# A change to a kernel

A Trainium2 kernel in raw Bass. Each change is traced through the code before it is run; then its result is given, and at the end why.

## The inputs

From the reference program:

~~~python
kernel_name = 'mk_adj_preln_d1_adj_r2_369c6d'
~~~

The reference program's inputs, by name, type and shape:

~~~text
x: float32 [64, 128, 128]
adj: float32 [64, 128, 128]
L0_gnn_w_se: float32 [3, 128]
L0_gnn_b_se: float32 [3]
L0_gnn_conv1_w: float32 [128, 128, 1]
L0_gnn_bn1_g: float32 [128]
L0_gnn_bn1_b: float32 [128]
L0_gnn_bn1_m: float32 [128]
L0_gnn_bn1_v: float32 [128]
L0_gnn_conv2_w: float32 [128, 128, 17]
L0_gnn_bn2_g: float32 [128]
L0_gnn_bn2_b: float32 [128]
L0_gnn_bn2_m: float32 [128]
L0_gnn_bn2_v: float32 [128]
L0_gnn_w_msg: float32 [128, 128]
L0_gnn_b_msg: float32 [128]
L0_gnn_w_ih: float32 [384, 256]
L0_gnn_b_ih: float32 [384]
L0_gnn_w_hh: float32 [384, 128]
L0_gnn_b_hh: float32 [384]
~~~

## The kernel

This version passes the check below. Parts that the changes do not touch are left out, as marked.

~~~python
from contextlib import ExitStack
import concourse.bass as bass
from concourse import mybir
F32 = mybir.dt.float32
F32R = mybir.dt.float32r
ALU = mybir.AluOpType
ACT = mybir.ActivationFunctionType
P = 128
NB = 64
GB = 8
NG = NB // GB
GW = GB * P
NCH = 2
# ... lines 14 to 43 left out
def gnn_kernel(nc, x_first, x_nm, x_t, adj_t, w_in, w_conv, w_gate, par_in, row_in, bias_in, ln_rows, out):
    ctx = ExitStack()
    with ctx:
# ... lines 47 to 62 left out
        xin = sb("xin", [P, GB, P])
# ... lines 64 to 69 left out
        hf = [sb(f"hf{i}", [P, GW]) for i in range(2)]
        h_hi = [sb(f"h_hi{i}", [P, GW], F32R) for i in range(2)]
# ... lines 72 to 107 left out
        x_landed, xh_landed, wa_landed, w2a_landed, w2b_landed, wg_landed, par_landed, row_landed, bias_landed, mask_landed = (
            sem("x_landed"), sem("xh_landed"), sem("wa_landed"), sem("w2a_landed"), sem("w2b_landed"),
            sem("wg_landed"), sem("par_landed"), sem("row_landed"), sem("bias_landed"), sem("mask_landed"))
        xt_landed = [sem(f"xt_landed{i}") for i in range(3)]
        rows_stored, col_landed = sem("rows_stored"), sem("col_landed")
# ... lines 113 to 117 left out
        row_split, sums_ready, wt_hi_ready, wt_lo_ready = (
            sem("row_split"), sem("sums_ready"), sem("wt_hi_ready"), sem("wt_lo_ready"))
        stats_ready, mv_ready, vpe_ready, scale_ready, rstd_ready, hn_ready, centred, h_hi_ready = (
            sem("stats_ready"), sem("mv_ready"), sem("vpe_ready"), sem("scale_ready"), sem("rstd_ready"),
            sem("hn_ready"), sem("centred"), sem("h_hi_ready"))
        half_stats, mv_first, vpe_first, rstd_first, hn_first, h_hi_first = (
            sem("half_stats"), sem("mv_first"), sem("vpe_first"), sem("rstd_first"), sem("hn_first"), sem("h_hi_first"))
        ht_ps, hf_ready, hg_ready, h_lo_ready = (
            sem("ht_ps"), sem("hf_ready"), sem("hg_ready"), sem("h_lo_ready"))
# ... lines 127 to 130 left out
        conv2_ps, mbs_ready, mb_ready, y_ready, xc_hi_ready, xc_lo_ready = (
            sem("conv2_ps"), sem("mbs_ready"), sem("mb_ready"), sem("y_ready"), sem("xc_hi_ready"),
            sem("xc_lo_ready"))
        msg_ps, raw_ready, s_ready, msg_ready, s_steps, slots_ready, rows_ps, rows_ready = (
            sem("msg_ps"), sem("raw_ready"), sem("s_ready"), sem("msg_ready"), sem("s_steps"), sem("slots_ready"), sem("rows_ps"),
# ... lines 136 to 140 left out
        ghn_ps, r_ps, gin_ps, z_ps, ghn_ready, r_ready, z_ready = (
            sem("ghn_ps"), sem("r_ps"), sem("gin_ps"), sem("z_ps"), sem("ghn_ready"), sem("r_ready"),
            sem("z_ready"))
        rg_ready, v_ready, cand_ready, diff_ready, sum_ready, zd_ready, out_ready = (
            sem("rg_ready"), sem("v_ready"), sem("cand_ready"), sem("diff_ready"), sem("sum_ready"),
            sem("zd_ready"), sem("out_ready"))
        BY_MATMUL = 1
        def every(first, count, step=2):
            return slice(first, first + step * (count - 1) + 1, step)
        def bank(i):
            return ps[:, i, :]
        def cols(c):
            return slice(c * CW, (c + 1) * CW)
        LAST = NCH * (NG - 1) + 1
        PART_BANKS = ((3, 4, 5, 6), (3, 4, 5, 6), (0, 1, 2, 7))
        PART_COLS = (slice(0, CW), slice(CW, CW + QW), slice(CW + QW, GW))
# ... lines 157 to 167 left out
        LOTS = [
# ... lines 169 to 182 left out
        LOT_OF_SUB = [3, 4, 5, 6, 7, 8, 9, 10, 11]
        LOT_OF_GATES = len(LOTS)
# ... lines 185 to 199 left out
            engine.wait_ge(s_steps, base + 4)
            engine.tensor_tensor(sq[:], sq[:], ssq[:, :, 2], ALU.add).then_inc(s_steps, 1)
            halves = right[:, :, 0:12].rearrange("p b (r h k) -> p b r h k", r=2, h=2)
            hi = left[:, :, 0:6].rearrange("p b (r k) -> p b r k", k=3)
            lo = left[:, :, 6:12].rearrange("p b (r k) -> p b r k", k=3)
            engine.wait_ge(s_steps, base + 5)
            engine.tensor_scalar(sq[:], sq[:], -0.5, None, ALU.mult).then_inc(s_steps, 1)
            engine.tensor_copy(halves[:, :, :, 0, :], hi.bitcast(F32)).then_inc(s_steps, 1)
            engine.wait_ge(s_steps, base + 7)
            engine.tensor_copy(left[:, :, 12], sq[:]).then_inc(s_steps, 1)
            engine.tensor_copy(halves[:, :, :, 1, :], lo.bitcast(F32)).then_inc(s_steps, 1)
            engine.wait_ge(s_steps, base + 9)
            engine.tensor_tensor(left[:, :, 13], sq[:], left[:, :, 12], ALU.subtract).then_inc(s_steps, 1)
            engine.wait_ge(s_steps, base + 10)
            engine.tensor_copy(right[:, :, 14:16], left[:, :, 12:14].bitcast(F32)).then_inc(slots_ready, 1)
# ... lines 215 to 222 stand in the diff
            sp.dma_start(wg, w_gate).then_inc(wg_landed, 16)
# ... lines 224 to 251 stand in the diff
                sp.dma_start(out[g - 1, :, cols(0)], ob[0]).then_inc(out_stored[0], 16)
                if g + 2 < NG:
                    sp.wait_ge(sum_ready, NCH * g)
                    sp.dma_start(xts[(g + 2) % 3][:], x_t[g + 2]).then_inc(xt_landed[(g + 2) % 3], 16)
                sp.wait_ge(out_ready, NCH * (g - 1) + 2)
                sp.dma_start(out[g - 1, :, cols(1)], ob[1]).then_inc(out_stored[1], 16)
                if g + 1 < NG:
                    sp.wait_ge(a_ready, NCH * (g + 1))
# ... lines 260 to 266 stand in the diff
                sp.wait_ge(out_ready, LAST + p)
                sp.dma_start(out[NG - 1, :, PART_COLS[p]], part_of(ob, p)).then_inc(out_stored[min(p, 1)], 16)
            sp.wait_ge(out_stored[0], 16 * NG)
            sp.wait_ge(out_stored[1], 16 * (NG + 1))
        @block.gpsimd
        def _(pool):
            pool.memset(ident[:], 0.0).then_inc(pool_set, 1)
            pool.memset(neg_half[:], -0.5).then_inc(pool_set, 1)
            pool.memset(par[:, HALVES:HALVES + 1], 0.5).then_inc(half_set, 1)
            pool.wait_ge(pool_set, 2)
            pool.affine_select(out=ident[:], in_=ident[:], compare_op=ALU.not_equal, fill=1.0, base=0,
                               pattern=[[-1, P]], channel_multiplier=1).then_inc(ident_ready, 1)
            pool.memset(row[:].bitcast(F32), 0.0).then_inc(row_ready, 1)
            pool.memset(ones[:].bitcast(F32), 0.0).then_inc(row_ready, 1)
            pool.wait_ge(row_ready, 2)
            pool.memset(ones[0:1, :].bitcast(F32), 1.0).then_inc(row_ready, 1)
            pool.memset(ones[32:33, :].bitcast(F32), 1.0).then_inc(row_ready, 1)
            pool.wait_ge(row_ready, 4)
            pool.memset(slots[:].bitcast(F32), 0.0).then_inc(pool_set, 1)
            pool.wait_ge(pool_set, 3)
# ... lines 287 to 301 stand in the diff
            def affine_power():
                pool.wait_ge(par_landed, 16)
                pool.tensor_scalar(two(V1), two(V1), EPS, None, ALU.add).then_inc(pool_par, 1)
                pool.wait_ge(pool_par, 1)
                pool.tensor_tensor(two(SC1), two(V1), neg_half[:, 0:2], ALU.pow).then_inc(pool_par, 1)
            def affine():
                pool.wait_ge(pool_par, 2)
                pool.tensor_tensor(two(SC1), two(SC1), two(G1), ALU.mult).then_inc(pool_par, 1)
                pool.wait_ge(pool_par, 3)
                pool.tensor_tensor(two(C1B), two(M1), two(SC1), ALU.mult).then_inc(pool_par, 1)
                pool.wait_ge(pool_par, 4)
                pool.tensor_tensor(two(C1B), two(B1), two(C1B), ALU.subtract).then_inc(pool_par, 1)
                pool.tensor_tensor(two(HR), two(BIR), two(BHR), ALU.add).then_inc(pool_par, 1)
                pool.wait_ge(pool_par, 6)
                pool.tensor_scalar(two(HR), two(HR), 0.5, None, ALU.mult).then_inc(pool_par, 1)
                pool.tensor_scalar(par[:, HN:HN + 1], par[:, BHN:BHN + 1], 0.5, None,
                                   ALU.mult).then_inc(pool_par, 1)
            pool.wait_ge(pool_set, 5)
            affine_power()
            ln_scale_first(0)
            ln_scale_first(1)
            affine()
            pool.wait_ge(row_split, 2)
            pool.wait_ge(row_landed, 32)
            pool.wait_ge(row_ready, 4)
# ... lines 327 to 338 stand in the diff
            act.dma_start(par[:, 0:NPAR], par_in).then_inc(par_landed, 16)
            act.dma_start(row_raw[0:1, :], row_in).then_inc(row_landed, 16)
            act.dma_start(row_raw[32:33, :], row_in).then_inc(row_landed, 16)
            def lot_high(n):
                source, first, count = LOTS[n]
                if n == 0:
                    act.wait_ge(wa_landed, 16)
                elif n == 1:
                    act.wait_ge(w2b_landed, 16)
                elif n == 2:
                    act.wait_ge(sums_ready, 3)
                elif n == 5:
                    act.wait_ge(sums_ready, 4)
                elif n == 6:
                    act.wait_ge(w2a_landed, 16)
                elif n == 8:
                    act.wait_ge(sums_ready, 5)
# ... lines 356 to 365 stand in the diff
            def h_rows_first():
                for c, src in ((0, 6), (1, 3)):
                    act.wait_ge(ht_ps, c + 1)
                    act.activation(h_hi[0][:, cols(c)], bank(src), ACT.Relu).then_inc(h_hi_first, 1)
            def hf_rows_first():
# ... lines 371 to 378 stand in the diff
                act.wait_ge(hf_ready, NCH * g + c + 1)
                upto(act, z_ps, NCH * (g - 2) + c + 1)
                act.activation(h_hi[g % 2][:, cols(c)], hf[g % 2][:, cols(c)], ACT.Copy).then_inc(h_hi_ready, 1)
            def graphs_of(g, c):
                act.wait_ge(msg_ps, g)
# ... lines 384 to 395 stand in the diff
                    upto(act, u_ready, g)
                    upto(act, v_lob_ready, 2 * g)
                act.activation(cp[:, 4 + c * HALF:4 + (c + 1) * HALF, :],
                               bank(src).rearrange("p (n b) -> p n b", b=GB), ACT.Relu,
                               bias=par[:, C1B:C1B + 1], scale=par[:, SC1:SC1 + 1]).then_inc(c_ready, 1)
            def v_high_b(g, part):
                if part == 0:
                    act.wait_ge(c_ready, NCH * g + NCH)
                    upto(act, conv2_ps, 9 * g)
                    act.activation(v_hi[:, 0, 1:1 + VN, :], cp[:, every(3, VN, 4), :],
                                   ACT.Copy).then_inc(v_hib_ready, 1)
                    return
                act.wait_ge(vtb_ready, 2 * g + 2)
                act.activation(v_hi[:, 1:3, 1:1 + VN, :], vtb[:], ACT.Copy).then_inc(v_hib_ready, 1)
            def v_high_u(g, part):
# ... lines 411 to 420 left out
            def m_shared(g, i):
# ... lines 422 to 424 left out
                else:
                    upto(act, y_ready, 7 * g)
                bias = dict(bias=par[:, C2B:C2B + 1]) if i == 0 else {}
                act.activation(mbs[i][:], ps[:, 0, 0:QW], ACT.Identity, scale=par[:, SC2:SC2 + 1],
                               **bias).then_inc(mbs_ready, 1)
            def messages(g, first=0):
                act.wait_ge(msg_ps, g + 1)
# ... lines 432 to 437 left out
                act.activation(msg[:, 0:6, :].rearrange("p (k b) d -> p k b d", b=3), both[:, 0:2, :, 0:P],
                               ACT.Relu).then_inc(msg_ready, 1)
                act.activation(msg[:, 6:8, :], both[:, 2, 0:2, 0:P], ACT.Relu).then_inc(msg_ready, 1)
            def raw_messages(g):
                act.wait_ge(raw_ready, 2 * (g - BY_MATMUL))
                act.activation(msg[:, 0:8, :], msg[:, 0:8, :], ACT.Relu).then_inc(msg_ready, 2)
            def factor_rows(g):
                act.wait_ge(rows_ps, g + 1)
                upto(act, dist_ps, g)
                act.activation(rows[:], bank(7).rearrange("p (k n) -> p k n", n=P), ACT.Copy).then_inc(rows_ready, 1)
# ... lines 448 to 453 left out
            def n_high(g, c, src):
                act.wait_ge(nmp_ps, NCH * g + c + 1)
                upto(act, z_ps, NCH * g)
                act.activation(n_hi[:, :, 4 * c:4 * c + 4], bank(src).rearrange("p (b n) -> p n b", n=P),
                               ACT.Copy).then_inc(n_hi_ready, 1)
            def xc_high(g):
                act.wait_ge(y_ready, 7 * g + 7)
                for c in range(NCH):
                    act.activation(xc_hi[:, cols(c)], y[:, cols(c)], ACT.Relu).then_inc(xc_hi_ready, 1)
            def ghn_rows(g, c):
                act.wait_ge(ghn_ps, NCH * g + c + 1)
                upto(act, out_ready, NCH * (g - 1) + c + 1)
                act.activation(gn[c][:], bank(3), ACT.Identity, bias=par[:, HN:HN + 1],
                               scale=0.5).then_inc(ghn_ready, 1)
            def reset_rows(g, c):
                act.wait_ge(r_ps, NCH * g + c + 1)
                upto(act, rg_ready, NCH * (g - 1) + c + 1)
                act.activation(gr[c], bank(4), ACT.Tanh, bias=par[:, HR:HR + 1], scale=0.5).then_inc(r_ready, 1)
            def update_rows(g, c):
                act.wait_ge(z_ps, NCH * g + c + 1)
                upto(act, zd_ready, NCH * (g - 1) + c + 1)
                act.activation(gz[c], bank(6), ACT.Tanh, bias=par[:, HZ:HZ + 1], scale=0.5).then_inc(z_ready, 1)
# ... lines 476 to 484 left out
            def part_update(p):
                act.wait_ge(z_ps, LAST + p)
                act.activation(part_of(gz, p), part_bank(p, 3), ACT.Tanh, bias=par[:, HZ:HZ + 1],
                               scale=0.5).then_inc(z_ready, 1)
                act.wait_ge(diff_ready, LAST - 1)
                act.wait_ge(z_ready, LAST + p)
                act.activation(hf[0][:, PART_COLS[p]], part_of(gz, p), ACT.Identity, bias=par[:, HALVES:HALVES + 1],
                               scale=-0.5).then_inc(stay_ready, 1)
            def part_candidate(p):
                act.wait_ge(v_ready, LAST + p)
                act.activation(part_of(gn, p), part_of(gn, p), ACT.Tanh,
                               bias=par[:, BIN:BIN + 1]).then_inc(cand_ready, 1)
            def candidate(g, c):
                act.wait_ge(v_ready, NCH * g + c + 1)
                act.activation(gn[c][:], gn[c][:], ACT.Tanh, bias=par[:, BIN:BIN + 1]).then_inc(cand_ready, 1)
            act.wait_ge(row_landed, 32)
            act.wait_ge(row_ready, 2)
# ... lines 502 to 508 stand in the diff
            act.wait_ge(pads_set, 2)
            conv1_rows(0, 0, 0)
            conv1_rows(0, 1, 7)
            lot_high(2)
            act.wait_ge(pads_set, 6)
            v_high_b(0, 0)
            hf_rows_first()
# ... lines 516 to 523 stand in the diff
            for n in range(6, 11):
                lot_high(n)
            v_high_u(0, 1)
            messages(0, 3)
            m_shared(0, 1)
            lot_high(11)
            factor_rows(0)
            lot_high(12)
            exponent(0)
            m_shared(0, 2)
            n_high(0, 0, 5)
            n_high(0, 1, 7)
            act.wait_ge(pool_par, 8)
# ... lines 537 to 549 stand in the diff
            v_high_b(1, 0)
            v_high_b(1, 1)
            messages(1)
            v_high_u(1, 0)
            v_high_u(1, 1)
            reset_rows(0, 1)
            for g in range(1, NG):
                ahead = g + 1 < NG
                update_rows(g - 1, 1)
                candidate(g - 1, 1)
                if g == 1:
                    m_shared(g, 0)
                    factor_rows(g)
                else:
                    factor_rows(g)
# ... lines 565 to 567 left out
                if ahead:
                    h_high(g + 1, 0)
                    h_high(g + 1, 1)
                    graphs_of(g + 1, 0)
                n_high(g, 0, 5)
                if ahead:
                    graphs_of(g + 1, 1)
# ... lines 575 to 592 left out
            act.wait_ge(half_set, 1)
            part_reset(0)
            part_update(0)
            part_ghn(1)
            part_candidate(0)
            part_ghn(2)
            part_update(1)
            part_update(2)
            part_reset(1)
            part_reset(2)
            part_candidate(1)
            part_candidate(2)
        @block.vector
        def _(dve):
            def stats_of(g, j):
# ... lines 608 to 633 stand in the diff
                dve.wait_ge(x_landed, 16 * (g + 1))
                for j in range(GB):
                    last = stats_of(g, j)
                last.then_inc(stats_ready, 1)
            def lot_low(n):
                source, first, count = LOTS[n]
                dve.wait_ge(wt_hi_ready, n + 1)
# ... lines 641 to 650 stand in the diff
            def some_moments(tiles):
                for j in range(tiles.start, tiles.stop):
                    last = dve.bn_aggr(mv[:, j, :], stats[:, j, :])
                last.then_inc(mv_first, 1)
            def ln_first(step, tiles):
                dve.wait_ge(mv_first, step + 1)
                dve.tensor_scalar(vpe[:, tiles], mv[:, tiles, 1], EPS, None, ALU.add).then_inc(vpe_first, 1)
            def offset(tiles):
                dve.scalar_tensor_tensor(out=nmr[:, tiles], in0=mv[:, tiles, 0], scalar=-1.0, in1=rstd[:, tiles],
                                         op0=ALU.mult, op1=ALU.mult).then_inc(rstd_ready, 1)
            def hn_rows_first(tiles):
                for j in range(tiles.start, tiles.stop):
                    last = dve.tensor_scalar(hn[:, j, :], xin[:, j, :], mv[:, j, 0:1], rstd[:, j:j + 1],
                                             ALU.subtract, ALU.mult)
                last.then_inc(hn_first, 1)
            def h_low_first(c, src):
                dve.wait_ge(h_hi_first, c + 1)
                dve.scalar_tensor_tensor(out=h_lo[0][:, cols(c)], in0=bank(src), scalar=0.0,
                                         in1=h_hi[0][:, cols(c)], op0=ALU.max,
# ... lines 670 to 708 left out
            def join_b(g, t):
                if t == 0:
                    dve.wait_ge(mbs_ready, 3 * g + 1)
                    upto(dve, y_ready, 7 * (g - 1) + 1)
# ... lines 713 to 716 left out
            def add_h(g):
# ... lines 718 to 720 left out
                dve.tensor_tensor(y[:].rearrange("p (j s b) -> p j s b", s=2, b=GB),
                                  hf[g % 2][:].rearrange("p (j s b) -> p j s b", s=2, b=GB),
                                  mb[:].rearrange("p l t b -> p (l t) b").unsqueeze(2).broadcast_to(
                                      [P, HALF, 2, GB]), ALU.add).then_inc(y_ready, 1)
            def y_at(s):
                return y[:].rearrange("p (l t s b) -> p l t s b", t=2, s=2, b=GB)[:, :, :, s, :]
            def add_shared(g, s):
                dve.wait_ge(mbs_ready, 3 * g + 2 + s)
                dve.wait_ge(y_ready, 7 * g + 1)
                dve.tensor_tensor(y_at(s), y_at(s),
                                  mbs[1 + s][:].rearrange("p (l b) -> p l b", b=GB).unsqueeze(2).broadcast_to(
                                      [P, QUART, 2, GB]), ALU.add).then_inc(y_ready, 1)
            def join_y(g, s, t):
                dve.wait_ge(conv2_ps, 9 * g + 3 * (1 + s) + 2 + t)
                dve.wait_ge(y_ready, 7 * g + 2 + 3 * s)
                at = y_at(s)[:, :, t, :]
                dve.scalar_tensor_tensor(out=at, in0=quarter(1 + t), scalar=par[:, SC2:SC2 + 1], in1=at,
                                         op0=ALU.mult, op1=ALU.add).then_inc(y_ready, 1)
            def xc_low(g, c):
                dve.wait_ge(xc_hi_ready, NCH * g + c + 1)
                upto(dve, z_ps, NCH * (g - 1) + c + 1)
                dve.scalar_tensor_tensor(out=xc_lo[:, cols(c)], in0=y[:, cols(c)], scalar=0.0, in1=xc_hi[:, cols(c)],
                                         op0=ALU.max, op1=ALU.subtract).then_inc(xc_lo_ready, 1)
            def raw_messages(g):
                dve.wait_ge(msg_ps, g + 1)
# ... lines 746 to 761 left out
            def masked(g, c):
                dve.wait_ge(e_ready, g + 1)
                dve.wait_ge(mask_landed, 16 * (g + 1))
                bs = slice(4 * c, 4 * c + 4)
                dve.tensor_tensor(aff[:, bs, :], aff[:, bs, :], mask[:, bs, :], ALU.mult).then_inc(a_ready, 1)
            def n_low(g, c, src):
                dve.wait_ge(n_hi_ready, NCH * g + c + 1)
                upto(dve, z_ps, NCH * g)
                bs = slice(4 * c, 4 * c + 4)
                dve.tensor_tensor(n_lo[:, :, bs], bank(src).rearrange("p (b n) -> p n b", n=P), n_hi[:, :, bs],
                                  ALU.subtract).then_inc(n_lo_ready, 1)
            def reset(g, c):
# ... lines 774 to 779 left out
                dve.tensor_tensor(gn[c][:], bank(5), gn[c][:], ALU.add).then_inc(v_ready, 1)
            def update(g, c):
                dve.wait_ge(cand_ready, NCH * g + c + 1)
                dve.tensor_tensor(gd[c], hf[g % 2][:, cols(c)], gn[c][:], ALU.subtract).then_inc(diff_ready, 1)
                dve.wait_ge(xt_landed[g % 3], 16 * (g // 3 + 1))
                dve.tensor_tensor(gn[c][:], gn[c][:], xts[g % 3][:, cols(c)], ALU.add).then_inc(sum_ready, 1)
                dve.wait_ge(z_ready, NCH * g + c + 1)
                dve.wait_ge(diff_ready, NCH * g + c + 1)
# ... lines 788 to 803 left out
            def part_hold(p):
                dve.wait_ge(z_ready, LAST + p)
                dve.scalar_tensor_tensor(out=part_of(gd, p), in0=part_of(gz, p), scalar=1.0,
                                         in1=hf[1][:, PART_COLS[p]], op0=ALU.add, op1=ALU.mult).then_inc(zd_ready, 1)
# ... lines 808 to 812 left out
            def part_keep(p):
                dve.wait_ge(cand_ready, LAST + p)
                dve.wait_ge(stay_ready, p + 1)
                dve.tensor_tensor(part_of(gn, p), part_of(gn, p), hf[0][:, PART_COLS[p]],
# ... lines 817 to 828 left out
            dve.wait_ge(xh_landed, 16)
# ... lines 830 to 833 left out
            some_moments(slice(0, 4))
            ln_first(0, slice(0, 4))
            dve.wait_ge(x_landed, 16)
            for j in range(4, GB):
                last = stats_of(0, j)
            last.then_inc(stats_ready, 1)
            dve.wait_ge(stats_ready, 1)
            some_moments(slice(4, GB))
            ln_first(1, slice(4, GB))
            dve.wait_ge(rstd_first, 1)
            hn_rows_first(slice(0, 4))
            dve.wait_ge(rstd_first, 2)
            offset(slice(6, GB))
            hn_rows_first(slice(4, 6))
# ... lines 848 to 871 left out
            lot_low(5)
            v_low_u(0, 0)
            join_b(0, 0)
            lot_low(6)
            level2_u(0)
            v_low_u(0, 1)
            join_b(0, 1)
            lot_low(7)
            v_low_u(0, 2)
            lot_low(8)
            distances(dve, 0)
            lot_low(9)
            add_h(0)
            add_shared(0, 0)
            join_y(0, 0, 0)
# ... lines 887 to 892 stand in the diff
            add_shared(0, 1)
            lot_low(12)
            n_low(0, 0, 5)
# ... lines 896 to 915 stand in the diff
            level2_b(1, 1)
            level1(1)
            v_low_b(1, 0)
            v_low_b(1, 1)
            level2_u(1)
            for part in range(3):
                v_low_u(1, part)
            reset(0, 1)
            for g in range(1, NG):
                ahead = g + 1 < NG
                if g == 1:
                    join_b(g, 0)
                    join_b(g, 1)
                    add_h(g)
# ... lines 930 to 937 left out
                if ahead:
                    ln_apply(g + 1, 0)
                    ln_apply(g + 1, 1)
# ... lines 941 to 944 left out
                if ahead:
                    h_low(g + 1, 0)
# ... lines 947 to 949 left out
                if ahead:
                    h_low(g + 1, 1)
# ... lines 952 to 956 left out
                if g + 2 < NG:
                    moments(g + 2)
# ... lines 959 to 979 left out
            part_hold(2)
            part_hold_x(1)
            part_hold_x(2)
            part_scaled(1)
            part_scaled(2)
            part_sum(1)
            part_sum(2)
            part_keep(1)
            part_out(1)
            part_keep(2)
            part_out(2)
        @block.tensor
        def _(pe):
            def three(dst, blk, hi, lo, start, stop):
# ... lines 994 to 1013 stand in the diff
            def conv1(g, c, dst):
                pe.wait_ge(h_lo_ready, NCH * g + c + 1)
                if c == 0:
                    if g == 1:
                        pe.wait_ge(y_ready, 7)
                    else:
                        upto(pe, mbs_ready, 3 * g)
                else:
                    upto(pe, n_lo_ready, NCH * g)
                three(bank(dst), CONV1, h_hi[g % 2][:, cols(c)], h_lo[g % 2][:, cols(c)], True,
                      True).then_inc(conv1_ps, 1)
            def messages(g, first=0):
                pe.wait_ge(c_ready, NCH * g + 1)
                pe.wait_ge(hg_ready, NCH * g + NCH)
                upto(pe, y_ready, 7 * g)
# ... lines 1029 to 1038 left out
                last.then_inc(msg_ps, 1)
            def factor_transposes(g):
                pe.wait_ge(slots_ready, g + 1)
                pe.wait_ge(c_ready, NCH * g + NCH)
                for k in range(4):
                    side, q = k % 2, k // 2
                    src = slots[:, side, 4 * q:4 * q + 4, :].rearrange("p b s -> p (b s)").bitcast(F32)
                    last = pe.transpose(ps[:, 7, k * P:(k + 1) * P], src, ident[:])
                last.then_inc(rows_ps, 1)
            def distance(g):
# ... lines 1049 to 1053 left out
                for q in range(2):
                    for i in range(4):
                        rs = slice(SLOT * i, SLOT * i + KD)
# ... lines 1057 to 1059 left out
            def gather(g, c, dst):
# ... lines 1061 to 1063 left out
                for i in range(4):
                    b = 4 * c + i
                    last = pe.matmul(ps[:, dst, i * P:(i + 1) * P], msg[:, b, :], aff[:, b, :], start=True, stop=True)
                last.then_inc(nmp_ps, 1)
            def sub_conv(g, q):
                i, v = q // 3, q % 3
                if g == 0:
                    pe.wait_ge(wt_lo_ready, LOT_OF_SUB[q])
                if i == 0:
                    if v == 0 and g == 0:
                        pe.wait_ge(c_ready, 1)
                    elif v == 0 and g <= BY_MATMUL:
                        pe.wait_ge(msg_ready, 2 * g + 2)
                    elif v == 0:
# ... lines 1078 to 1080 left out
                else:
                    if v == 0:
                        pe.wait_ge(v_lou_ready, 3 * g + (3 if i == 2 else 1))
                        pe.wait_ge(mbs_ready, 3 * g + i)
                    elif i == 1:
# ... lines 1086 to 1088 left out
                    else:
                        pe.wait_ge(y_ready, 7 * g + 2 + v)
                dst = quarter(v)
                taps = SUBS[q]
                for k, blk in enumerate(taps):
                    last = three(dst, blk, v_hi[:, q, k:k + QUART, :], v_lo[:, q, k:k + QUART, :], k == 0,
                                 k == len(taps) - 1)
                last.then_inc(conv2_ps, 1)
            def gates_h(g, c, ahead):
                h = (h_hi[g % 2][:, cols(c)], h_lo[g % 2][:, cols(c)])
                if c == 0:
                    pe.wait_ge(e_ready, g + 1)
                    if g == 0:
                        pe.wait_ge(wt_lo_ready, LOT_OF_GATES - 1)
                else:
                    pe.wait_ge(ghn_ready, NCH * g + 1)
                three(bank(3), HH(N), *h, True, True).then_inc(ghn_ps, 1)
                if c:
                    pe.wait_ge(r_ready, NCH * g + 1)
                three(bank(4), HH(R), *h, True, False)
                if c:
                    pe.wait_ge(z_ready, NCH * g + 1)
                three(bank(6), HH(Z), *h, True, False)
            def gates_n(g, c):
                nm = [n[:, c * HALF:(c + 1) * HALF, :] for n in (n_hi, n_lo)]
                if c == 0:
                    pe.wait_ge(n_lo_ready, NCH * g + NCH)
                    if g == 0:
                        pe.wait_ge(wt_lo_ready, LOT_OF_GATES)
                three(bank(4), IH(R, 1), *nm, False, False)
                if c:
                    pe.wait_ge(v_ready, NCH * g + 1)
                three(bank(5), IH(N, 1), *nm, True, False)
                three(bank(6), IH(Z, 1), *nm, False, False)
            def gates_xc(g, c):
                xc = (xc_hi[:, cols(c)], xc_lo[:, cols(c)])
                pe.wait_ge(xc_lo_ready, NCH * g + c + 1)
                three(bank(4), IH(R, 0), *xc, False, True).then_inc(r_ps, 1)
                if g < NG - 1:
                    three(bank(5), IH(N, 0), *xc, False, True).then_inc(gin_ps, 1)
                    three(bank(6), IH(Z, 0), *xc, False, True).then_inc(z_ps, 1)
                else:
                    three(bank(6), IH(Z, 0), *xc, False, True).then_inc(z_ps, 1)
                    three(bank(5), IH(N, 0), *xc, False, True).then_inc(gin_ps, 1)
            def part_n_of_h(p):
                h = (h_hi[1][:, PART_COLS[p]], h_lo[1][:, PART_COLS[p]])
                if p == 1:
                    pe.wait_ge(ghn_ready, LAST)
                else:
                    pe.wait_ge(mbs_ready, 3 * NG)
                    pe.wait_ge(y_ready, 7 * NG)
# ... lines 1140 to 1146 left out
            def part_gate(p, gate_no, dst, done):
                h = (h_hi[1][:, PART_COLS[p]], h_lo[1][:, PART_COLS[p]])
                nm, xc = part_inputs(p)
                if p == 1:
                    pe.wait_ge(z_ready if gate_no == Z else r_ready, LAST)
                three(part_bank(p, dst), HH(gate_no), *h, True, False)
                three(part_bank(p, dst), IH(gate_no, 1), *nm, False, False)
                pe.wait_ge(xc_lo_ready, NCH * NG)
                three(part_bank(p, dst), IH(gate_no, 0), *xc, False, True).then_inc(done, 1)
            def part_n(p):
                nm, xc = part_inputs(p)
                if p == 1:
                    pe.wait_ge(v_ready, LAST)
                three(part_bank(p, 2), IH(N, 1), *nm, True, False)
                three(part_bank(p, 2), IH(N, 0), *xc, False, True).then_inc(gin_ps, 1)
            def keep_busy(count):
                for _ in range(count):
                    pe.matmul(bank(4), idle[:, 0:P], idle[:], start=True, stop=True)
# ... lines 1165 to 1173 stand in the diff
            conv1(0, 1, 7)
            keep_busy(5)
            sub_conv(0, 0)
            sub_conv(0, 1)
            sub_conv(0, 2)
            pe.wait_ge(row_split, 3)
            pe.wait_ge(row_ready, 4)
            messages(0, 3)
            sub_conv(0, 3)
            sub_conv(0, 4)
            sub_conv(0, 5)
            factor_transposes(0)
            sub_conv(0, 6)
            distance(0)
            sub_conv(0, 7)
            sub_conv(0, 8)
            gather(0, 0, 5)
            gather(0, 1, 7)
            gates_h(0, 0, True)
# ... lines 1193 to 1200 stand in the diff
            messages(1)
            gates_xc(0, 1)
            for g in range(1, NG):
                ahead = g + 1 < NG
                sub_conv(g, 0)
                if g > 1:
                    factor_transposes(g)
                sub_conv(g, 1)
                if g > 1:
                    distance(g)
                sub_conv(g, 2)
                if g == 1:
                    factor_transposes(g)
                sub_conv(g, 3)
                if g == 1:
# ... lines 1216 to 1234 left out
                else:
                    for p in (1, 2):
                        part_n_of_h(p)
                    for p in (1, 2):
                        part_gate(p, Z, 3, z_ps)
                    for p in (1, 2):
                        part_gate(p, R, 1, r_ps)
                    for p in (1, 2):
                        part_n(p)
def upto(engine, semaphore, count):
    if count > 0:
        engine.wait_ge(semaphore, count)
def kernel(**inputs):
    import numpy as np
    import concourse.bacc as bacc
    from concourse.bass_utils import run_bass_kernel_spmd
    def given(name):
        return np.asarray(inputs["L0_gnn_" + name])
# ... lines 1253 to 1260 stand in the diff
    arrays["w_in"] = np.concatenate(
        [given("conv1_w")[:, :, 0].T, given("w_msg").T, given("w_se").T, none], axis=1)
    arrays["w_conv"] = given("conv2_w").transpose(1, 2, 0)
    w_ih = given("w_ih").reshape(3, P, 2, P).transpose(3, 0, 2, 1).reshape(P, 6, P)
    w_hh = given("w_hh").reshape(3, P, P).transpose(2, 0, 1)
    arrays["w_gate"] = np.concatenate([w_ih, w_hh], axis=1)
    arrays["par_in"] = np.stack(
        [given(n) for n in ("bn1_g", "bn2_g", "bn1_b", "bn2_b", "bn1_m", "bn2_m", "bn1_v", "bn2_v")]
        + list(given("b_ih").reshape(3, P)) + list(given("b_hh").reshape(3, P)), axis=1)
    one = np.concatenate([given("b_msg"), given("b_se"), np.zeros(1, x.dtype)])
    arrays["row_in"] = np.concatenate([one, one, one])[None, :]
    arrays["bias_in"] = np.broadcast_to(one, (P, MW))
    arrays = {k: np.ascontiguousarray(v) for k, v in arrays.items()}
    nc = bacc.Bacc("TRN2", target_bir_lowering=False, num_devices=1)
    args = [nc.dram_tensor(k, v.shape, mybir.dt.from_np(v.dtype), kind="ExternalInput").ap()
            for k, v in arrays.items()]
# ... lines 1277 to 1279 left out
    got = run_bass_kernel_spmd(nc, [arrays], core_ids=[0]).results[0]["out"]
    return np.ascontiguousarray(got.reshape(NG, P, P, GB).transpose(0, 3, 2, 1)).reshape(NB, P, P)
~~~

## The check

Each version is built for the chip and then run in the instruction-level simulator with its race detector on. The run must end, and the outputs must be finite and agree with the reference within bounds. A version can fail by a data race, a semaphore race, a deadlock, NaN or inf, wrong values, a read of memory that it has not written, or a refusal by the build. The simulator fills memory that was never written with NaN and refuses most reads of bytes that still belong to an earlier tile.

## Change 1, to the kernel above

~~~diff
--- before.py
+++ after.py
@@ -215,8 +215,8 @@
         block = ctx.enter_context(nc.Block())
         @block.sync
         def _(sp):
-            sp.dma_start(xin[:, 0:4, :], x_first[0, :, 0:4, :]).then_inc(xh_landed, 16)
-            sp.dma_start(xin[:, 4:8, :], x_first[0, :, 4:8, :]).then_inc(x_landed, 16)
+            sp.dma_start(xin[:, 0:4, :], x_first[:, 0:4, :]).then_inc(xh_landed, 16)
+            sp.dma_start(xin[:, 4:8, :], x_first[:, 4:8, :]).then_inc(x_landed, 16)
             sp.dma_start(w_a[:], w_in).then_inc(wa_landed, 16)
             sp.dma_start(w2[:, 0:8, :], w_conv[:, 0:8, :]).then_inc(w2a_landed, 16)
             sp.dma_start(w2[:, 8:TAPS, :], w_conv[:, 8:TAPS, :]).then_inc(w2b_landed, 16)
@@ -224,28 +224,28 @@
             sp.dma_start(bias[:], bias_in).then_inc(bias_landed, 16)
             sp.dma_start(mask[:], adj_t[0]).then_inc(mask_landed, 16)
             def column_rows(g):
-                sp.wait_ge(scale_ready, g - 1)
-                upto(sp, col_landed, 16 * (g - 2))
+                sp.wait_ge(scale_ready, g)
+                upto(sp, col_landed, 16 * (g - 1))
                 sp.dma_start(ln_rows.rearrange("k (p b) -> p k b", b=GB), scale[:]).then_inc(rows_stored, 16)
-                sp.wait_ge(rows_stored, 16 * (g - 1))
-                sp.wait_ge(wt_lo_ready, LOT_OF_GATES)
-                if g > 2:
+                sp.wait_ge(rows_stored, 16 * g)
+                sp.wait_ge(wt_lo_ready, LOT_OF_SUB[8])
+                if g > 1:
                     sp.wait_ge(hf_ready, NCH * g)
                 sp.dma_start(col_ln, ln_rows.unsqueeze(0).broadcast_to([P, 2, GW])).then_inc(col_landed, 16)
             sp.wait_ge(hn_ready, NCH)
             sp.wait_ge(hn_first, 2)
-            sp.dma_start(xin[:], x_first[1]).then_inc(x_landed, 16)
+            sp.dma_start(xin[:], x_nm[0]).then_inc(x_landed, 16)
             for g in range(2):
                 sp.dma_start(xts[g][:], x_t[g]).then_inc(xt_landed[g], 16)
             sp.wait_ge(a_ready, NCH)
             sp.dma_start(mask[:], adj_t[1]).then_inc(mask_landed, 16)
-            sp.wait_ge(hn_ready, 2 * NCH)
-            sp.wait_ge(hn_first, 3)
-            sp.dma_start(xin[:], x_nm[0]).then_inc(x_landed, 16)
-            sp.wait_ge(ht_ps, 2 * NCH)
+            column_rows(1)
+            sp.wait_ge(stats_ready, 2)
+            sp.dma_start(xin[:], x_nm[1]).then_inc(x_landed, 16)
+            sp.wait_ge(ht_ps, NCH)
             sp.dma_start(xts[2][:], x_t[2]).then_inc(xt_landed[2], 16)
             sp.wait_ge(stats_ready, 3)
-            sp.dma_start(xin[:], x_nm[1]).then_inc(x_landed, 16)
+            sp.dma_start(xin[:], x_nm[2]).then_inc(x_landed, 16)
             column_rows(2)
             for g in range(1, NG):
                 sp.wait_ge(out_ready, NCH * (g - 1) + 1)
@@ -260,7 +260,7 @@
                     sp.dma_start(mask[:], adj_t[g + 1]).then_inc(mask_landed, 16)
                 if g + 3 < NG:
                     sp.wait_ge(stats_ready, g + 3)
-                    sp.dma_start(xin[:], x_nm[g + 1]).then_inc(x_landed, 16)
+                    sp.dma_start(xin[:], x_nm[g + 2]).then_inc(x_landed, 16)
                 if g + 2 < NG:
                     column_rows(g + 2)
             for p in range(3):
@@ -287,15 +287,12 @@
             pool.memset(slots[:, 0, :, 14:16].bitcast(F32), 1.0).then_inc(pool_set, 1)
             pool.memset(slots[:, 1, :, 12:14].bitcast(F32), 1.0).then_inc(pool_set, 1)
             def ln_scale_first(step):
-                tiles = (slice(0, 4), slice(4, GB), slice(0, GB))[step]
+                tiles = (slice(0, 4), slice(4, GB))[step]
                 pool.wait_ge(vpe_first, step + 1)
-                if step == 2:
-                    pool.wait_ge(hn_ready, NCH)
-                    pool.wait_ge(hn_first, 2)
                 pool.tensor_tensor(rstd[:, tiles], vpe[:, tiles], neg_half[:, tiles], ALU.pow).then_inc(rstd_first, 1)
             def ln_scale(g):
-                pool.wait_ge(vpe_ready, 2 * (g - 1))
-                upto(pool, rows_stored, 16 * (g - 2))
+                pool.wait_ge(vpe_ready, 2 * g)
+                upto(pool, rows_stored, 16 * (g - 1))
                 pool.tensor_tensor(scale[:, 1, :], vpe[:], neg_half[:], ALU.pow).then_inc(scale_ready, 1)
             def two(i):
                 return par[:, i:i + 2]
@@ -327,12 +324,12 @@
             pool.wait_ge(pool_par, 8)
             pool.tensor_tensor(row[32:33, :], row_raw[32:33, :], row_hi[32:33, :], ALU.subtract).then_inc(row_split, 1)
             pool.wait_ge(row_split, 3)
-            ln_scale_first(2)
-            pool.wait_ge(rstd_first, 3)
+            ln_scale(1)
+            pool.wait_ge(scale_ready, 1)
             for g in range(1, NG):
                 if g + 1 < NG:
                     ln_scale(g + 1)
-                    pool.wait_ge(scale_ready, g)
+                    pool.wait_ge(scale_ready, g + 1)
                 distances(pool, g)
         @block.scalar
         def _(act):
@@ -356,10 +353,9 @@
                 elif n == 11:
                     act.wait_ge(wg_landed, 16)
                 act.activation(wt_hi[:, first:first + count, :], source, ACT.Copy).then_inc(wt_hi_ready, 1)
-            def ln_rows_first(g):
-                act.wait_ge(rstd_ready, g + 1)
-                upto(act, ht_ps, NCH * g)
-                for j in range(4 if g else 6, GB):
+            def ln_rows_first():
+                act.wait_ge(rstd_ready, 1)
+                for j in range(6, GB):
                     last = act.activation(hn[:, j, :], xin[:, j, :], ACT.Identity, bias=nmr[:, j:j + 1],
                                           scale=rstd[:, j:j + 1])
                 last.then_inc(hn_ready, NCH)
@@ -371,8 +367,7 @@
                 for c, src in ((0, 6), (1, 3)):
                     act.wait_ge(h_lo_ready, c + 1)
                     act.activation(hf[0][:, cols(c)], bank(src), ACT.Relu).then_inc(hf_ready, 1)
-            def by_graphs(g, c, src):
-                upto(act, msg_ps, g)
+            def by_graphs_first(c, src):
                 act.activation(hg[:, :, c * HALF:(c + 1) * HALF], bank(src).rearrange("p (n b) -> p b n", b=GB),
                                ACT.Relu).then_inc(hg_ready, 1)
             def h_high(g, c):
@@ -384,12 +379,6 @@
                 act.activation(hg[:, :, c * HALF:(c + 1) * HALF],
                                hf[g % 2][:, cols(c)].rearrange("p (n b) -> p b n", b=GB),
                                ACT.Copy).then_inc(hg_ready, 1)
-            def h_rows(g, c, src):
-                act.wait_ge(ht_ps, NCH * g + c + 1)
-                upto(act, diff_ready, NCH * (g - 2) + c + 1)
-                upto(act, z_ps, NCH * (g - 2) + c + 1)
-                act.activation(h_hi[g % 2][:, cols(c)], bank(src), ACT.Relu)
-                act.activation(hf[g % 2][:, cols(c)], bank(src), ACT.Relu).then_inc(hf_ready, 1)
             def conv1_rows(g, c, src):
                 act.wait_ge(conv1_ps, NCH * g + c + 1)
                 if c == 0:
@@ -502,7 +491,7 @@
             act.activation(row[0:1, :], row_raw[0:1, :], ACT.Copy).then_inc(row_split, 1)
             act.activation(row_hi[32:33, :], row_raw[32:33, :], ACT.Copy).then_inc(row_split, 1)
             lot_high(0)
-            ln_rows_first(0)
+            ln_rows_first()
             h_rows_first()
             lot_high(1)
             act.wait_ge(pool_par, 5)
@@ -516,8 +505,8 @@
             lot_high(3)
             v_high_b(0, 1)
             lot_high(4)
-            by_graphs(0, 0, 6)
-            by_graphs(0, 1, 3)
+            by_graphs_first(0, 6)
+            by_graphs_first(1, 3)
             lot_high(5)
             v_high_u(0, 0)
             m_shared(0, 0)
@@ -537,13 +526,12 @@
             ghn_rows(0, 0)
             xc_high(0)
             reset_rows(0, 0)
-            ln_rows_first(1)
             update_rows(0, 0)
             candidate(0, 0)
-            h_rows(1, 0, 0)
-            h_rows(1, 1, 1)
-            by_graphs(1, 0, 0)
-            by_graphs(1, 1, 1)
+            h_high(1, 0)
+            h_high(1, 1)
+            graphs_of(1, 0)
+            graphs_of(1, 1)
             conv1_rows(1, 0, 2)
             conv1_rows(1, 1, 7)
             ghn_rows(0, 1)
@@ -608,26 +596,26 @@
                 return dve.bn_stats(stats[:, j, :], xin[:, j, :])
             def moments(g):
                 dve.wait_ge(stats_ready, g + 1)
-                dve.wait_ge(hn_ready, 2 * NCH)
-                dve.wait_ge(hn_first, 3)
-                upto(dve, vpe_ready, 2 * (g - 2))
+                dve.wait_ge(hn_ready, NCH)
+                dve.wait_ge(hn_first, 2)
+                upto(dve, vpe_ready, 2 * (g - 1))
                 for j in range(GB):
                     last = dve.bn_aggr(mv[:, j, :], stats[:, j, :])
                 last.then_inc(mv_ready, 1)
-                dve.wait_ge(mv_ready, g - 1)
-                dve.wait_ge(rstd_first, 3)
-                upto(dve, scale_ready, g - 2)
+                dve.wait_ge(mv_ready, g)
+                dve.wait_ge(rstd_first, 2)
+                upto(dve, scale_ready, g - 1)
                 dve.tensor_scalar(vpe[:], mv[:, :, 1], EPS, None, ALU.add).then_inc(vpe_ready, 1)
-                upto(dve, rows_stored, 16 * (g - 2))
+                upto(dve, rows_stored, 16 * (g - 1))
                 dve.tensor_copy(scale[:, 0, :], mv[:, :, 0]).then_inc(vpe_ready, 1)
             def ln_apply(g, c):
-                dve.wait_ge(col_landed, 16 * (g - 1))
+                dve.wait_ge(col_landed, 16 * g)
                 dve.wait_ge(xt_landed[g % 3], 16 * (g // 3 + 1))
-                dve.wait_ge(diff_ready, NCH * (g - 2) + c + 1)
+                upto(dve, diff_ready, NCH * (g - 2) + c + 1)
                 dst = hf[g % 2][:, cols(c)]
                 dve.tensor_tensor(dst, xts[g % 3][:, cols(c)], col_ln[:, 0, cols(c)],
                                   ALU.subtract).then_inc(centred, 1)
-                dve.wait_ge(centred, NCH * (g - 2) + c + 1)
+                dve.wait_ge(centred, NCH * (g - 1) + c + 1)
                 dve.scalar_tensor_tensor(out=dst, in0=dst, scalar=0.0, in1=col_ln[:, 1, cols(c)], op0=ALU.max,
                                          op1=ALU.mult).then_inc(hf_ready, 1)
             def ln_stats(g):
@@ -641,10 +629,7 @@
                 dve.tensor_tensor(wt_lo[:, first:first + count, :], source, wt_hi[:, first:first + count, :],
                                   ALU.subtract).then_inc(wt_lo_ready, 1)
             def h_low(g, c):
-                if g == 1:
-                    dve.wait_ge(hf_ready, NCH * g + c + 1)
-                else:
-                    dve.wait_ge(h_hi_ready, NCH * (g - 2) + c + 1)
+                dve.wait_ge(h_hi_ready, NCH * (g - 1) + c + 1)
                 upto(dve, z_ps, NCH * (g - 2) + c + 1)
                 dve.tensor_tensor(h_lo[g % 2][:, cols(c)], hf[g % 2][:, cols(c)], h_hi[g % 2][:, cols(c)],
                                   ALU.subtract).then_inc(h_lo_ready, 1)
@@ -887,6 +872,7 @@
             lot_low(10)
             join_y(0, 0, 1)
             ln_stats(1)
+            moments(1)
             masked(0, 0)
             masked(0, 1)
             lot_low(11)
@@ -896,20 +882,14 @@
             n_low(0, 1, 7)
             join_y(0, 1, 0)
             join_y(0, 1, 1)
-            dve.wait_ge(stats_ready, 2)
-            dve.wait_ge(hn_ready, NCH)
-            some_moments(slice(0, GB))
-            ln_first(2, slice(0, GB))
             xc_low(0, 0)
             xc_low(0, 1)
-            dve.wait_ge(rstd_first, 3)
-            offset(slice(4, GB))
-            dve.wait_ge(ht_ps, NCH)
-            hn_rows_first(slice(0, 4))
+            ln_apply(1, 0)
+            ln_apply(1, 1)
+            h_low(1, 0)
             reset(0, 0)
+            h_low(1, 1)
             update(0, 0)
-            h_low(1, 0)
-            h_low(1, 1)
             ln_stats(2)
             moments(2)
             level2_b(1, 0)
@@ -994,20 +974,10 @@
                 pe.matmul(dst, wt_hi[:, blk, :], hi, start=start, stop=False)
                 pe.matmul(dst, wt_hi[:, blk, :], lo, start=False, stop=False)
                 return pe.matmul(dst, wt_lo[:, blk, :], hi, start=False, stop=stop)
-            def h_transpose(g, c, dst):
-                if g == 0:
-                    pe.wait_ge(hn_first, c + 1)
-                    if c:
-                        pe.wait_ge(hn_ready, NCH)
-                elif g == 1 and c == 0:
-                    pe.wait_ge(hn_first, 3)
-                else:
-                    pe.wait_ge(hn_ready, NCH * g + c + 1)
-                if g == 1:
-                    if c == 0:
-                        pe.wait_ge(mbs_ready, 3)
-                    else:
-                        pe.wait_ge(y_ready, 6)
+            def h_transpose(c, dst):
+                pe.wait_ge(hn_first, c + 1)
+                if c:
+                    pe.wait_ge(hn_ready, NCH)
                 for j in range(4):
                     last = pe.transpose(ps[:, dst, j * P:(j + 1) * P], hn[:, 4 * c + j, :], ident[:])
                 last.then_inc(ht_ps, 1)
@@ -1165,9 +1135,9 @@
             pe.wait_ge(idle_set, 1)
             keep_busy(16)
             pe.wait_ge(ident_ready, 1)
-            h_transpose(0, 0, 6)
+            h_transpose(0, 6)
             keep_busy(1)
-            h_transpose(0, 1, 3)
+            h_transpose(1, 3)
             keep_busy(3)
             pe.wait_ge(wt_lo_ready, 1)
             conv1(0, 0, 0)
@@ -1193,8 +1163,6 @@
             gates_n(0, 0)
             gates_xc(0, 0)
             gates_h(0, 1, True)
-            h_transpose(1, 0, 0)
-            h_transpose(1, 1, 1)
             gates_n(0, 1)
             conv1(1, 0, 2)
             conv1(1, 1, 7)
@@ -1253,8 +1221,8 @@
     x = np.asarray(inputs["x"]).reshape(NG, GB, P, P)
     adj = np.asarray(inputs["adj"]).reshape(NG, GB, P, P)
     arrays = {}
-    arrays["x_first"] = x[:2].reshape(2, GB, GB, 16, P).transpose(0, 3, 1, 2, 4).reshape(2, P, GB, P)
-    arrays["x_nm"] = x[2:].transpose(0, 2, 1, 3)
+    arrays["x_first"] = x[0].reshape(GB, GB, 16, P).transpose(2, 0, 1, 3).reshape(P, GB, P)
+    arrays["x_nm"] = x[1:].transpose(0, 2, 1, 3)
     arrays["x_t"] = x.transpose(0, 3, 2, 1).reshape(NG, P, GW)
     arrays["adj_t"] = adj.transpose(0, 3, 1, 2)
     none = np.zeros((P, 1), x.dtype)
~~~

### Trace

1. Hunks in order.
- SP: `x_first` loses its leading index.
- `column_rows(g)`: counts on `scale_ready`, `col_landed`, `rows_stored` rise by one group; `wt_lo_ready` wait becomes `LOT_OF_SUB[8]`; `hf_ready` wait from g > 1. `column_rows(1)` is added; `xin` takes `x_nm[0..2]`; the `xts[2]` load waits `ht_ps` ≥ `NCH`.
- SP loop: `x_nm[g + 2]`.
- Pool: `ln_scale_first` loses step 2; `ln_scale` counts shift.
- Pool: `ln_scale(1)` added; loop waits `scale_ready` ≥ g + 1.
- ACT: `ln_rows_first`, `by_graphs_first` serve group 0 only; `h_rows` removed; calls renamed; group 1 uses `h_high`, `graphs_of`.
- DVE: `moments`, `ln_apply`, `h_low` counts shift; `moments(1)`, `ln_apply(1, c)` added; `h_low(1, c)` moved.
- PE: `h_transpose` for group 0 only (banks 6, 3); the transposes into banks 0, 1 go.
- Host: `x_first` is [128, 8, 128]; `x_nm` holds groups 1 to 7.

2. Indices. `x_nm[k]` is group k + 1. SP loads groups 1, 2, 3 before the loop; trip g = 1 loads `x_nm[3]` (group 4), trip g = 4 loads `x_nm[6]` (group 7). In range. `x_landed` reaches 32 with `x_nm[0]`, which `ln_stats(1)` awaits as 16·2. The `x_first` reshape equals the old one at index 0.

3. Overwrites of `xin`. Group 1's load keeps `hn_ready` ≥ 2 and `hn_first` ≥ 2. Group 1's `xin` now has one printed reader, `stats_of(1, j)`, since both normalising calls are removed; `sp.wait_ge(stats_ready, 2)` covers it. Group 3's load waits `stats_ready` ≥ 3.

4. Statistics chain. `moments(1)`: `stats_ready` ≥ 2; `hn_first` ≥ 2 covers the readers of `mv`; `mv_ready` ≥ 1; `rstd_first` ≥ 2 covers Pool's reads of `vpe`; `vpe_ready` goes to 2. `ln_scale(1)` waits 2, gives `scale_ready` 1. `column_rows(1)` waits 1, stores, waits `rows_stored` ≥ 16. `moments(2)`: `vpe_ready` ≥ 2, `mv_ready` ≥ 2, `scale_ready` ≥ 1, `rows_stored` ≥ 16. Group 7: `vpe_ready` 14, `scale_ready` 7, `col_landed` 112 = 16·7. Old counts `hn_ready` 4, `hn_first` 3, `rstd_first` 3, `ht_ps` 4 appear in no printed wait any longer.

5. `hf_ready`: group 0 gives 2, `ln_apply(1, c)` gives 3 and 4, which `h_high(1, c)` awaits (2 + c + 1). `h_hi_ready` gets 1, 2 from `h_high(1, c)`, matching `h_low(1, c)`; g = 2 needs 3, 4. `centred` likewise. `column_rows(2)` waits `hf_ready` ≥ 4, so `col_ln` is not overwritten under `ln_apply(1)`. `hf[1]`, `h_hi[1]`, `h_lo[1]` get their first printed writes here.

6. Cycle? DVE reaches `moments(1)` after `lot_low(10)`; Pool's earlier waits (`row_split`, `pool_par`) need nothing later. SP before `column_rows(1)` needs `a_ready` ≥ 2, from `masked(0, 1)`, ahead of `ln_apply`. In `h_low(1, 0)` DVE needs `h_high(1, 0)`, which ACT issues after `candidate(0, 0)`. `candidate(0, 0)` does `act.wait_ge(v_ready, NCH * g + c + 1)`, so `v_ready` ≥ 1.

7. Who raises `v_ready` to 1? The last line of `reset`: `dve.tensor_tensor(gn[c][:], bank(5), gn[c][:], ALU.add).then_inc(v_ready, 1)`. The other printed candidates are the `part_*` helpers at the end of the DVE stream. The new DVE order is `ln_apply(1, 0)`, `ln_apply(1, 1)`, `h_low(1, 0)`, `reset(0, 0)`, `h_low(1, 1)`, `update(0, 0)`. So `reset(0, 0)` stands behind `h_low(1, 0)`.

8. What `h_low(1, 0)` waits on: `dve.wait_ge(h_hi_ready, NCH * (g - 1) + c + 1)`, that is ≥ 1. The only printed increment is `act.activation(h_hi[g % 2][:, cols(c)], hf[g % 2][:, cols(c)], ACT.Copy).then_inc(h_hi_ready, 1)` in `h_high`; group 0 uses `h_hi_first`. The old count `NCH * (g - 2) + c + 1` gave 1 for g = 2, c = 0, so the semaphore stood at 0 until `h_high(2, 0)` in the passing version: nothing earlier raises it. The ACT order is `reset_rows(0, 0)`, `update_rows(0, 0)`, `candidate(0, 0)`, `h_high(1, 0)`, `h_high(1, 1)`.

9. The cycle, with values. DVE stops at `h_hi_ready` ≥ 1 (value 0). ACT stops at `v_ready` ≥ 1 (value 0), in `candidate(0, 0)`, before `h_high(1, 0)`. Could an earlier left-out line raise `v_ready`? `candidate(0, 0)` relies on 1 meaning that `reset(0, 0)` has written `gn[0]`, and `gates_n(0, 1)` uses the same count; the passing numbering leaves no room for an earlier increment. The Trainium skill, "PSUM — Partial Sum Buffer", states that the ScalarE and VectorE queues are strict FIFO, so neither instruction passes its blocked predecessor. In the passing version `reset(0, 0)` and `update(0, 0)` came before `h_low(1, 0)`, so the wait resolved. Now each engine waits on the other on every schedule; PE stalls in `gates_n(0, 1)` on `v_ready` ≥ 1.

10. Any fault before the stall? The new early write is the `col_ln` DMA. `LOT_OF_SUB[8]` = 11 means `lot_low(0..10)` are complete; `lot_high(n)` is complete before `lot_low(n)`. ACT loads lots up to 12, so lots 11 and 12 are still open; lot 11 waits `wg_landed`, so it belongs to the gate weights. Whether `col_ln` shares bytes with a weight buffer, and which, lies in left-out lines. SP also has `a_ready` ≥ 2 by then.

11. `xts[2]` load. `ht_ps` ≥ 2 covers both remaining transposes, the last reads of `hn`; ACT and DVE writes of `hn` precede them. `ln_apply(1, c)` reads `xts[1]` after `xt_landed[1]` ≥ 16 and `col_ln` after `col_landed` ≥ 16. All operands are SBUF, of forms already used for g ≥ 2.

12. Removed waits. `mbs_ready` ≥ 3 and `y_ready` ≥ 6 guarded banks 0 and 1 for transposes that no longer exist. `conv1(1, 0)` keeps `y_ready` ≥ 7 for bank 2. `by_graphs_first` loses `upto(act, msg_ps, 0)`, an empty wait; `graphs_of(1, c)` has `msg_ps` ≥ 1. These group 1 accesses lie beyond the stall.

13. Weighing. Steps 6 to 9 give a two-engine cycle from printed lines alone, certain on every schedule. A race on `col_ln` would come earlier but rests on unprinted aliasing and has the `wt_lo_ready` ≥ 11 wait against it. The forecast is a deadlock: DVE at `h_low(1, 0)`, ACT at `candidate(0, 0)`.

Verdict before the run: it deadlocks (chance of passing: 2 in 100).

### Result

The version deadlocked.

~~~text
DeadlockException: Deadlock detected!
simulate(): machine quiescent with 23 timeline(s) still parked — deadlock:
  core 0 I-1222: parked on SemWait { wait: SyncWait { sync_type: semaphore, id: 135, ant_name: Some("h_hi_ready"), wait_mode: sem_ge_imm, wait_value: Some(1), wait_reg: None }, receive_overhead_ns: 7 }
  core 0 I-234: parked on SemWait { wait: SyncWait { sync_type: semaphore, id: 130, ant_name: Some("vpe_ready"), wait_mode: sem_ge_imm, wait_value: Some(4), wait_reg: None }, receive_overhead_ns: 8 }
  core 0 I-2596: parked on SemWait { wait: SyncWait { sync_type: semaphore, id: 187, ant_name: Some("v_ready"), wait_mode: sem_ge_imm, wait_value: Some(1), wait_reg: None }, receive_overhead_ns: 29 }
  core 0 I-478: parked on SemWait { wait: SyncWait { sync_type: semaphore, id: 187, ant_name: Some("v_ready"), wait_mode: sem_ge_imm, wait_value: Some(1), wait_reg: None }, receive_overhead_ns: 8 }
[cut]
~~~

## Trying a fix

Steps 6 to 9 of the trace found this cycle: the message has I-1222 parked on `h_hi_ready` at 1, and I-2596 and I-478 on `v_ready` at 1. This repair issues `reset(0, 0)` ahead of `h_low(1, 0)`; the rest of the listing is cut.

~~~diff
--- before.py
+++ after.py
@@ -887,6 +887,6 @@
             ln_apply(1, 0)
             ln_apply(1, 1)
+            reset(0, 0)
             h_low(1, 0)
-            reset(0, 0)
             h_low(1, 1)
             update(0, 0)
~~~

`reset(0, 0)` raises `v_ready` to 1, so `candidate(0, 0)` passes and `h_high(1, 0)` and `h_high(1, 1)` follow, with `hf_ready` already supplied by `ln_apply`. Neither needs `update(0, 0)`, so both `h_low` calls can resolve before it. No count changes. The remaining risk is a race that the stall hid. A pass is likely. Chance of passing: 82 in 100.

The patched version passed the check.

The pass confirms that the crossed waits were the fault and that the race feared over `col_ln` did not show in this check; the patched version was not run on a chip. The patch cures the cycle and adds no wait. It gives up the place of `h_low(1, 0)` ahead of `reset(0, 0)`, one part of the change. Another place to mend is ACT, with `h_high(1, 0)` ahead of `candidate(0, 0)`.

## Why change 1 failed

The rule comes from the code: a `wait_ge` holds everything behind it in that engine's stream, so an increment that another engine needs before it can meet that wait must not stand behind it. Before the change, `reset(0, 0)` stood ahead of `h_low(1, 0)`, which protected ACT's order. A chip would hang too (not run): the Trainium skill, "Debugging Trainium Hangs", names unsatisfiable semaphore waits as a cause of hangs.

The trace in hindsight. Step 9 decided it, joining the waits of steps 6 to 8. Steps 7 and 9 inferred that no left-out line raises `v_ready` earlier; the waits parked on value 1 bear that out, and two such waits fit the PE stall that step 9 predicted. Step 13's "from printed lines alone" therefore says too much, since the cycle rested on that inference about left-out lines. Step 10 left open the unprinted aliasing of `col_ln`; the patched version keeps the `LOT_OF_SUB[8]` wait, and the check reported no race there.

To carry over. When a change reorders calls in one engine's stream or gives a wait a new producer on another engine, list for each new wait the instruction that raises the count and every wait ahead of it in its own stream. If one of those is met, directly or through other engines, only by an instruction behind the new wait, the engines block each other.
